# A change to a kernel

A Trainium2 kernel in raw Bass. Each change is traced through the code before it is run; then its result is given, and at the end why.

## The inputs

From the reference program:

~~~python
kernel_name = 'mk_prb_d1_jaxref_r4_2dd148'
~~~

The reference program's inputs, by name, type and shape:

~~~text
L0_attn_x: float32 [4, 1024, 256]
L0_attn_Wq: float32 [256, 256]
L0_attn_bq: float32 [256]
L0_attn_Wk: float32 [256, 256]
L0_attn_bk: float32 [256]
L0_attn_Wv: float32 [256, 256]
L0_attn_bv: float32 [256]
L0_attn_Wo: float32 [256, 256]
L0_attn_bo: float32 [256]
L0_ffn_router_w: float32 [16, 256]
L0_ffn_router_b: float32 [16]
L0_ffn_w1: float32 [1024, 256]
L0_ffn_b1: float32 [1024]
L0_ffn_w2: float32 [256, 1024]
L0_ffn_b2: float32 [256]
~~~

## The kernel

This version passes the check below. Parts that the changes do not touch are left out, as marked.

~~~python
from contextlib import ExitStack
import numpy as np
import concourse.bass as bass
from concourse import mybir
F32 = mybir.dt.float32
BF16 = mybir.dt.bfloat16
I32 = mybir.dt.int32
ALU = mybir.AluOpType
ACT = mybir.ActivationFunctionType
AX = mybir.AxisListType
P = 128
B, T, D = 4, 1024, 256
H, HD = 16, 16
F, NBLK, TOPK = 1024, 16, 4
NT = T // P
KB = D // P
FB = F // P
GH = 4
NG = H // GH
HALF = 512
QT = T // NG
VW = 2 * HD
# ... lines 23 to 25 left out
SROWS = KROWS + NPIECE
Q_PIECE = (0, 1, 2, 0, 1, 0)
K_PIECE = (0, 0, 0, 1, 1, 2)
BIG = 1e30
LOWEST = -3e38
EPS = 1e-5
# ... lines 32 to 38 stand in the diff
PROJ = [("proj", r, c) for r in range(4) for c in range(2)]
X_TURNS = [("xnT", u) for u in range(NT // 2)]
NEXT_ROW = {0: X_TURNS[0:2], 1: X_TURNS[2:4], 2: PROJ[0:1], 3: PROJ[1:2], 4: PROJ[2:3], 5: PROJ[3:4],
            7: PROJ[4:5], 8: PROJ[5:6], 9: PROJ[6:7], 10: PROJ[7:8]}
# ... lines 43 to 69 stand in the diff
DVE_FIRST, DVE_STEPS = 7, 31
# ... lines 71 to 81 stand in the diff
class Ring:
    def __init__(self, order, slots):
        self.order, self.slots, self.n = order, slots, 0
    def take(self, *what):
        assert self.order[self.n] == what, (self.order[self.n], what)
        self.n += 1
        return (self.n - 1) % self.slots, self.n - 1
    def end(self):
        assert self.n == len(self.order)
def block_kernel(nc, x, wqT, bq, wkT, bk, wvT, bv, woT, bo, rwT, rb, w1T, b1, w2T, b2,
                 cos_c, sin_c, ident_c, identb_c, tri_c, sel_c, piece_scratch, max_scratch, out):
    with ExitStack() as ctx:
        def sb(name, shape, dt=F32):
            return ctx.enter_context(nc.sbuf_tensor(name, shape, dt))
        def sem(name):
            return ctx.enter_context(nc.semaphore(name))
        s_bank = ctx.enter_context(nc.psum_tensor("s_bank", [P, S_SLOTS, HALF], F32))
        m_bank = ctx.enter_context(nc.psum_tensor("m_bank", [P, M_SLOTS, HALF], F32))
        o_bank = ctx.enter_context(nc.psum_tensor("o_bank", [P, 2, HALF], F32))
        x_sb = sb("x_sb", [P, NT, D])
        xnT = sb("xnT", [P, KB, T])
        yT = sb("yT", [P, KB, T])
        acc = sb("acc", [P, NT, D])
# ... lines 105 to 130 left out
        oT = sb("oT", [P, T])
        y_sb = sb("y_sb", [P, NT, D])
        unsel = sb("unsel", [P, NT, NBLK], BF16)
        unselT = sb("unselT", [P, T], BF16)
        logits = sb("logits", [P, NT, NBLK + TOPK])
# ... lines 136 to 145 left out
        mv = sb("mv", [P, NT, 2])
        rstd = sb("rstd", [P, NT])
        var = sb("var", [P, NT])
# ... lines 149 to 154 stand in the diff
        bias_in = sem("bias_in")
        wqk_in, wv_in, w1_in, w2_in, wo_in = (sem(n) for n in ("wqk_in", "wv_in", "w1_in", "w2_in", "wo_in"))
        mask_in = sem("mask_in")
        rope_in = sem("rope_in")
        ones_set = sem("ones_set")
        pad_set = sem("pad_set")
        ln_step = sem("ln_step")
        xn_ready = sem("xn_ready")
        acc_ready = sem("acc_ready")
        s_fill = sem("s_fill")
# ... lines 165 to 170 stand in the diff
        roped = sem("roped")
        high_done = sem("high_done")
        rest_done = sem("rest_done")
        mid_done = sem("mid_done")
        low_done = sem("low_done")
        pieces_out = [sem("pieces_out0"), sem("pieces_out1")]
        stacked = [sem("stacked0"), sem("stacked1")]
        unsel_ready = sem("unsel_ready")
        max_pcs = sem("max_pcs")
        max_out = sem("max_out")
        max_left = sem("max_left")
        max_rows = sem("max_rows")
        pv_done = sem("pv_done")
        o_out = sem("o_out")
        stored = sem("stored")
        x_rows = x.rearrange("(b t p) d -> b p t d", p=P, t=NT)
        out_rows = out.rearrange("(b t p) d -> b p t d", p=P, t=NT)
        scratch_out = max_scratch.rearrange("k (r n) -> (k r) n", n=P)
        def quarter(g):
            return slice(g * QT, (g + 1) * QT)
        def rope_pair(r):
            return rope_sb[:, r % 2, 0, :], rope_sb[:, r % 2, 1, :]
        block = ctx.enter_context(nc.Block())
        @block.sync
# ... lines 195 to 201 stand in the diff
            sp.dma_start(bqk_sb[:, 0, :], bq).then_inc(bqk_in, 16)
            sp.dma_start(bqk_sb[:, 1, :], bk).then_inc(bqk_in, 16)
            sp.dma_start(cos_sb[:], cos_c).then_inc(rope_in, 16)
            sp.dma_start(sin_sb[:], sin_c).then_inc(rope_in, 16)
            sp.dma_start(wv_sb[:, :, 0:D], wvT.rearrange("(k p) n -> p k n", p=P)).then_inc(wv_in, 16)
            sp.dma_start(wv_sb[:, :, D:D + NBLK], rwT.rearrange("(k p) n -> p k n", p=P)).then_inc(wv_in, 16)
# ... lines 208 to 218 left out
            def store_pieces(row, r):
                sp.wait_ge(low_done, row * 4 + r + 1)
                if r == 0:
                    for stack in stacked:
                        sp.nop(nofuse=True)
                        sp.wait_ge(stack, row * 2 * STACK_INC + BASE)
                sp.dma_start(piece_scratch[r], pieces[:, r % 2, :, :]).then_inc(pieces_out[r // 2], 16)
            def load_stacks(row, g, groups_done):
                mb = g // 2
                sp.wait_ge(pieces_out[mb], row * 32 + 32 + BASE)
                sp.nop(nofuse=True)
                if groups_done is not None:
                    sp.wait_ge(pv_done, groups_done * NU + BASE)
                for qk, stack, order in ((0, q_st, Q_PIECE), (1, k_st, K_PIECE)):
                    heads = piece_scratch[2 * mb + qk, (g % 2) * GH * HD:(g % 2 + 1) * GH * HD]
                    heads = heads.rearrange("(c d) k n -> k d c n", d=HD)
                    for t in range(NTERM):
                        sp.dma_start(stack[t * HD:(t + 1) * HD, g % 2, :, :],
                                     heads[order[t]]).then_inc(stacked[g % 2], 16)
            for r in range(2):
                store_pieces(0, r)
# ... lines 240 to 270 stand in the diff
                pool.wait_ge(turned, row * 4 + r + 1)
                if r == 0:
                    pool.wait_ge(rope_in, 32)
                _, y2 = rope_pair(r)
                nc.gpsimd.tensor_tensor(y2, y2, sin_sb[:], ALU.mult).then_inc(sin_done, 1)
            def low_piece(row, r):
                pool.wait_ge(mid_done, row * 4 + r + 1)
# ... lines 278 to 280 left out
            def rope_all(row):
                rope_sin(row, 0)
                rope_sin(row, 1)
                low_piece(row, 0)
                low_piece(row, 1)
                rope_sin(row, 2)
                rope_sin(row, 3)
                low_piece(row, 2)
                low_piece(row, 3)
            def place_maxima(b, g):
                pool.wait_ge(m_out, m_count(b, ("maxT", g)))
                pool.nop(nofuse=True)
                pool.dma_start(scratch_out, max_pcT[:]).then_inc(max_out, 16)
                pool.wait_ge(max_out, (b * NG + g + 1) * 16)
                pool.sem_inc(max_left, 1)
                pool.wait_ge(pv_done, (b * NG + max(g - 1, 0)) * NU + BASE)
# ... lines 297 to 299 left out
            pool.sem_inc(max_left, BASE)
            nc.gpsimd.memset(unselT[:], 0.0).then_inc(ones_set, 1)
            nc.gpsimd.memset(v_sb[:, :, :, HD:VW], 1.0).then_inc(ones_set, 1)
            pool.wait_ge(ones_set, 2)
            nc.gpsimd.memset(k_st[KROWS:P, :, :, :], 1.0).then_inc(ones_set, 1)
            pool.wait_ge(ones_set, 3)
            rope_all(0)
# ... lines 307 to 320 stand in the diff
            act.sem_inc(o_out, BASE)
            def bank_of(ring, count, *what):
                slot, n = ring.take(*what)
                act.wait_ge(s_fill, count + n + 1)
                return s_bank[:, slot, :]
            def high_piece(row, r):
                y, _ = rope_pair(r)
                act.wait_ge(roped, row * 4 + r + 1)
                if r == 2:
                    act.wait_ge(pieces_out[0], row * 32 + 32 + BASE)
                elif r == 0:
                    act.wait_ge(pieces_out[1], row * 32 + BASE)
                nc.scalar.activation(pieces[:, r % 2, 0, :], y, ACT.Copy).then_inc(high_done, 1)
            def mid_piece(row, r):
                _, y2 = rope_pair(r)
                act.wait_ge(rest_done, row * 4 + r + 1)
                nc.scalar.activation(pieces[:, r % 2, 1, :], y2, ACT.Copy).then_inc(mid_done, 1)
            def take_v(t, bank):
                nc.scalar.activation(v_sb[:, t, :, 0:HD], bank[:, 0:D].rearrange("p (h d) -> p h d", h=H),
                                     ACT.Copy).then_inc(s_out, 1)
            first = Ring(S_FIRST, S_SLOTS)
            for r in range(2):
                high_piece(0, r)
                mid_piece(0, r)
                act.wait_ge(ones_set, 2)
                for t in range(r * NT // 2, (r + 1) * NT // 2):
                    take_v(t, bank_of(first, 0, "v", t))
            for r in range(2, 4):
# ... lines 349 to 360 stand in the diff
                        for i in range(2):
                            m = 2 * u + i
                            last = nc.scalar.activation(hT[:, m, :], bank[:, i * QT:(i + 1) * QT], ACT.Relu,
                                                        bias=b1_sb[:, m:m + 1])
                        last.then_inc(s_out, 1)
                def take_o(g, c):
                    act.wait_ge(pv_done, b * NG * NU + g * NU + (4 if c == 0 else NU) + BASE)
                    nc.scalar.activation(oT[:, c * HALF:(c + 1) * HALF], o_bank[:, c, :],
                                         ACT.Copy).then_inc(o_out, 1)
                def exps(g, k):
                    c, j = UNITS[k]
                    w = (c + 1) * HALF - max(c * HALF, j * P)
                    act.wait_ge(pv_done, b * NG * NU + max(g * NU + k - P_SLOTS + 1, 0) + BASE)
                    for h in range(GH):
                        nc.scalar.activation(probs[:, k % P_SLOTS, h, 0:w], filled("score", g, k, h)[:, 0:w], ACT.Exp,
                                             scale=SCALE).then_inc(s_out, 1)
                act.wait_ge(bias_in, 16 * 5)
                hidden(0)
                hidden(1)
                for g in range(NG):
                    if g in (1, 3):
# ... lines 382 to 406 stand in the diff
            pe.sem_inc(pv_done, BASE)
            def s_bank_free(ring, count, *what):
                slot, n = ring.take(*what)
                pe.wait_ge(s_out, count + max(n - S_SLOTS + 1, 0) + BASE)
                return s_bank[:, slot, :]
            def turn_x(u, bank):
                for k in range(KB):
                    for i in range(2):
                        at = (2 * k + i) * P
                        last = nc.tensor.transpose(bank[:, at:at + P], x_sb[:, 2 * u + i, k * P:(k + 1) * P], ident[:])
                last.then_inc(m_fill, 1)
            def project(r, c, k, bank):
                mb, w = r // 2, (wq_sb, wk_sb)[r % 2]
                last = nc.tensor.matmul(bank, w[:, k, mb * P:(mb + 1) * P],
                                        xnT[:, k, c * HALF:(c + 1) * HALF], start=(k == 0), stop=(k == KB - 1))
                if k == KB - 1:
                    last.then_inc(m_fill, 1)
            def route(bank):
                for t in range(NT):
                    for k in range(KB):
                        last = nc.tensor.matmul(bank[:, t * NBLK:(t + 1) * NBLK], xnT[:, k, t * P:(t + 1) * P],
                                                wv_sb[:, k, D:D + NBLK], start=(k == 0), stop=(k == KB - 1))
                last.then_inc(m_fill, 1)
            def values(t, bank):
                for k in range(KB):
                    last = nc.tensor.matmul(bank[:, 0:D], xnT[:, k, t * P:(t + 1) * P], wv_sb[:, k, 0:D],
                                            start=(k == 0), stop=(k == KB - 1))
                last.then_inc(s_fill, 1)
            def turn_unselected(row, bank):
                pe.wait_ge(unsel_ready, row + 1)
                for t in range(NT):
                    last = nc.tensor.transpose(bank.bitcast(BF16)[0:NBLK, t * P:(t + 1) * P], unsel[:, t, :], identb[:])
                last.then_inc(m_fill, 1)
            def m_bank_free(ring, count, *what):
                slot, n = ring.take(*what)
                pe.wait_ge(m_out, count + max(n - M_SLOTS + 1, 0) + BASE)
# ... lines 443 to 449 left out
            pe.wait_ge(m_out, NT // 2 + BASE)
            for r in range(4):
# ... lines 452 to 455 left out
                if r == 1:
                    pe.wait_ge(wv_in, 32)
                    route(m_bank_free(mfirst, 0, "logits"))
                    for t in range(NT):
                        values(t, s_bank_free(sfirst, 0, "v", t))
            pe.wait_ge(mask_in, 48)
            turn_unselected(0, m_bank_free(mfirst, 0, "unselT"))
            pe.wait_ge(w1_in, 16)
            pe.wait_ge(w2_in, 16)
            pe.wait_ge(ones_set, 3)
# ... lines 466 to 478 stand in the diff
                        o = bank[:, i * QT:(i + 1) * QT]
# ... lines 480 to 499 stand in the diff
                    for n in range(first, end):
                        h, (i, c, w) = n % GH, MAXU[n // GH]
                        bank = m_free("max", g, n)
                        nc.tensor.matmul(bank[:, 0:w], q_st[0:KROWS, g % 2, h, i * P:(i + 1) * P],
                                         k_st[0:KROWS, g % 2, h, c * HALF:c * HALF + w],
                                         start=True, stop=True).then_inc(m_fill, 1)
                def turn_maxima(g, bank):
                    pe.wait_ge(max_pcs, b * NG + g + 1)
                    nc.tensor.transpose(bank.bitcast(BF16)[0:NPIECE * GH * NT, 0:P],
                                        max_pc[:].rearrange("p k r -> p (k r)"), identb[:]).then_inc(m_fill, 1)
                def turn_o(g, c):
                    pe.wait_ge(o_out, b * 2 * NG + 2 * g + c + 1 + BASE)
                    bank = m_free("oT", g, c)
                    for t in range(4):
                        last = nc.tensor.transpose(bank[:, t * P:(t + 1) * P],
                                                   oT[:, c * HALF + t * P:c * HALF + (t + 1) * P], ident[:])
                    last.then_inc(m_fill, 1)
                def scores(g, k, h):
                    c, j = UNITS[k]
                    q0 = max(c * HALF, j * P)
                    w = (c + 1) * HALF - q0
                    bank = s_free("score", g, k, h)
                    last = nc.tensor.matmul(bank[:, 0:w], k_st[0:SROWS, g % 2, h, j * P:(j + 1) * P],
                                            q_st[0:SROWS, g % 2, h, q0:q0 + w], start=True, stop=not diagonal(c, j))
                    if diagonal(c, j):
                        last = nc.tensor.matmul(bank[:, 0:P], tri_k, identb[:], start=False, stop=True)
                    last.then_inc(s_fill, 1)
                def pv(g, k):
# ... lines 528 to 533 stand in the diff
                        last = nc.tensor.matmul(o_bank[h * VW:(h + 1) * VW, c, q0:HALF], v_sb[:, j, g * GH + h, :],
# ... lines 535 to 565 stand in the diff
                                max_units(g + 1, k * GH + h, k * GH + h + 1)
                            if next_row and next_row[0][0][0] == "xnT":
                                what = next_row.pop(0)[0]
                                if h % 2 == 0:
                                    pe.wait_ge(xn_ready, (b + 1) * NT + 2 * what[1] + 2)
                                    turn_x(what[1], m_free(*what))
                            elif next_row and h % 2 == 1:
                                what, s = next_row.pop(0)
                                if what == ("proj", 0, 0) and s == 0:
                                    pe.wait_ge(m_out, m_count(b, ("xnT", NT // 2 - 1)))
# ... lines 576 to 584 stand in the diff
                        pv(g, k)
                ffn_tile(3, 0, m_free("ffn", 3, 0))
# ... lines 587 to 595 stand in the diff
                    bank = s_free("yT", u)
                    for t in range(4):
# ... lines 598 to 605 stand in the diff
                    for i in range(2):
                        t = 2 * u + i
                        for k in range(KB):
# ... lines 609 to 624 stand in the diff
                done = row * LN_STEPS + NT
                dve.wait_ge(ln_step, done)
                plain()
                def next_step(ins):
                    nonlocal done
                    ins.then_inc(ln_step, 1)
                    done = done + 1
                    dve.wait_ge(ln_step, done)
                for t in range(NT):
                    nc.vector.bn_aggr(mv[:, t, :], stats[:, t, :]).then_inc(ln_step, 1)
                done = done + NT
                dve.wait_ge(ln_step, done)
# ... lines 637 to 646 left out
            def ln_apply():
                for t in range(NT):
                    nc.vector.tensor_scalar(x_sb[:, t, :], x_sb[:, t, :], mv[:, t, 0:1], rstd[:, t:t + 1],
                                            ALU.subtract, ALU.mult).then_inc(xn_ready, 1)
# ... lines 651 to 654 left out
            def take_xnT(u, bank):
                t = slice(2 * u * P, 2 * (u + 1) * P)
                nc.vector.tensor_copy(xnT[:, :, t], bank.rearrange("p (k n) -> p k n", k=KB)).then_inc(m_out, 1)
            def take_projection(r, c, bank, low_count):
                mb, qk = r // 2, r % 2
# ... lines 660 to 669 left out
            def route(bank, count, link):
# ... lines 671 to 675 left out
                for t in range(NT):
                    last = nc.vector.max(top8[:, t, :], logits[:, t, 0:NBLK])
# ... lines 678 to 680 left out
                for t in range(NT):
                    last = nc.vector.match_replace(marked[:, t, :], top4[:, t, :], logits[:, t, :], -LOWEST)
# ... lines 683 to 685 left out
            def take_unselected(bank):
                nc.vector.tensor_copy(unselT[0:NBLK, :], bank.bitcast(BF16)[0:NBLK, :]).then_inc(m_out, 1)
            def rope_sum(row, r, link):
                y, y2 = rope_pair(r)
                if r == 0:
                    dve.wait_ge(rope_in, 32)
                dve.wait_ge(turned, row * 4 + r + 1)
                link(nc.vector.tensor_tensor(y, y, cos_sb[:], ALU.mult))
                dve.wait_ge(sin_done, row * 4 + r + 1)
                nc.vector.tensor_tensor(y, y, y2, ALU.add).then_inc(roped, 1)
            def rest(row, r):
                y, y2 = rope_pair(r)
                dve.wait_ge(high_done, row * 4 + r + 1)
                nc.vector.tensor_tensor(y2, y, pieces[:, r % 2, 0, :], ALU.subtract).then_inc(rest_done, 1)
# ... lines 700 to 706 left out
            first = Ring(M_FIRST, M_SLOTS)
# ... lines 708 to 730 left out
            route(bank, first.n + BASE, first_link)
# ... lines 732 to 734 left out
            for r in range(2, 4):
                rope_sum(0, r, first_link)
                rest(0, r)
            bank = first_filled("unselT")
            dve.wait_ge(ones_set, 1)
# ... lines 740 to 747 stand in the diff
                def link(ins):
                    steps[0] += 1
                    ins.then_inc(dve_step, 1)
                    dve.wait_ge(dve_step, b * DVE_STEPS + DVE_FIRST + steps[0])
                def max_units(g, first, end):
                    for n in range(first, end):
                        h, (i, c, w) = n % GH, MAXU[n // GH]
                        bank = filled("max", g, n)
                        to = part_max[:, g % 2, h, i, c:c + 1]
                        if c * HALF + w == (i + 1) * P:
                            plain()
                            ins = nc.vector.tensor_tensor_reduce(bank[:, 0:w], bank[:, 0:w], tri[:, HALF - w:HALF],
                                                                 1.0, LOWEST, ALU.add, ALU.max, to)
                        else:
                            ins = nc.vector.tensor_reduce(to, bank[:, 0:w], AX.X, ALU.max)
                        ins.then_inc(m_out, 1)
                def split_maxima(g):
                    dve.wait_ge(m_out, m_count(b, ("max", g, NMAX - 1)))
                    link(nc.vector.tensor_reduce(row_max[:], part_max[:, g % 2].rearrange("p h i c -> p (h i) c"),
                                                 AX.X, ALU.max))
                    link(nc.vector.tensor_scalar(max_pc[:, 0, :], row_max[:], -1.0, None, ALU.mult))
                    link(nc.vector.scalar_tensor_tensor(max_rest[:], row_max[:], -1.0, max_pc[:, 0, :],
                                                        ALU.mult, ALU.subtract))
                    link(nc.vector.tensor_copy(max_pc[:, 1, :], max_rest[:]))
                    nc.vector.tensor_tensor(max_pc[:, 2, :], max_rest[:], max_pc[:, 1, :],
                                            ALU.subtract).then_inc(max_pcs, 1)
                def copy_maxima(g):
                    bank = filled("maxT", g)
# ... lines 776 to 785 stand in the diff
                    o = y_sb[:, 4 * c:4 * c + 4, g * GH * HD:(g + 1) * GH * HD].rearrange("p t (h d) -> p t h d", h=GH)
                    nc.vector.tensor_tensor(o, bank[:, :, :, 0:HD],
                                            recip[:, c, :, :, None].broadcast_to([P, 4, GH, HD]),
                                            ALU.mult).then_inc(m_out, 1)
                def next_half(r, c):
# ... lines 791 to 800 stand in the diff
                    copy_maxima(g)
# ... lines 802 to 853 stand in the diff
    angle = (np.arange(1, T + 1, dtype=np.float32)[:, None] * theta[None, :]).astype(np.float64)
    lane = np.arange(P) % (HD // 2)
    sign = np.where(np.arange(P) % HD < HD // 2, -1.0, 1.0)
    cos = np.cos(angle).T[lane].astype(np.float32)
    sin = (np.sin(angle).T[lane] * sign[:, None]).astype(np.float32)
    tri = np.zeros((P, HALF), np.float32)
    tri[:, HALF - P:] = np.where(np.arange(P)[None, :] > np.arange(P)[:, None], -BIG, 0.0)
    sel = np.zeros((P, FB, P), np.float32)
# ... lines 862 to 890 left out
~~~

## The check

Each version is built for the chip and then run in the instruction-level simulator with its race detector on. The run must end, and the outputs must be finite and agree with the reference within bounds. A version can fail by a data race, a semaphore race, a deadlock, NaN or inf, wrong values, a read of memory that it has not written, or a refusal by the build. The simulator fills memory that was never written with NaN and refuses most reads of bytes that still belong to an earlier tile.

## Change 1, to the kernel above

~~~diff
--- before.py
+++ after.py
@@ -32,7 +32,8 @@
 SCALE = 1.0 / float(HD) ** 0.5
 UNITS = [(c, j) for c in range(2) for j in range(NT) if j * P < (c + 1) * HALF]
 NU = len(UNITS)
-MAXU = [(i, c, min(HALF, (i + 1) * P - c * HALF)) for i in range(NT) for c in range(2) if c * HALF < (i + 1) * P]
+ALL_MAXU = [(i, c, min(HALF, (i + 1) * P - c * HALF)) for i in range(NT) for c in range(2) if c * HALF < (i + 1) * P]
+MAXU = [ALL_MAXU[n] for n in (2, 1, 3, 7, 4, 6, 8, 10, 11, 9, 0, 5)]
 NMAX = GH * len(MAXU)
 S_SLOTS, M_SLOTS, P_SLOTS = 3, 3, 3
 LAG = 2
@@ -43,27 +44,26 @@
 S_FIRST = [("v", t) for t in range(NT)]
 M_FIRST = X_TURNS + PROJ[0:4] + [("logits",)] + PROJ[4:8] + [("unselT",)]
 S_ORDER = [("hidden", q, u) for q in range(2) for u in range(FB // 2)]
-M_ORDER = [("max", 0, n) for n in range(16)]
-for _i in range(2):
-    M_ORDER += [("ffn", 0, _i)] + [("max", 0, n) for n in range(16 + 8 * _i, 24 + 8 * _i)]
-M_ORDER += [("max", 0, n) for n in range(32, NMAX)]
+M_ORDER = [("max", 0, n) for n in range(NMAX)]
 for _g in range(NG):
     M_ORDER += [("maxT", _g)]
     if _g in (0, 2):
         M_ORDER += [("ffn", 1 + _g // 2, i) for i in range(2)]
     else:
         S_ORDER += [("hidden", 2 + _g // 2, u) for u in range(FB // 2)]
+    if _g:
+        M_ORDER += [("oT", _g - 1, c) for c in range(2)]
     for _k in range(NU):
         S_ORDER += [("score", _g, _k, h) for h in range(GH)]
         if _g + 1 < NG:
             M_ORDER += [("max", _g + 1, n) for n in range(_k * GH, (_k + 1) * GH)]
         else:
             M_ORDER += NEXT_ROW.get(_k, [])
-        if _k == 3 and _g:
-            M_ORDER += [("oT", _g - 1, c) for c in range(2)]
 S_ORDER += [("v", t) for t in range(4)] + [("yT", u) for u in range(4)] + [("v", t) for t in range(4, NT)]
 M_ORDER += [("ffn", 3, 0), ("oT", 3, 0), ("oT", 3, 1), ("ffn", 3, 1), ("logits",)]
 M_ORDER += [("out", u) for u in range(NT // 2)] + [("unselT",)]
+S_LAST = [what for what in S_ORDER if what[0] != "v"]
+M_LAST = [what for what in M_ORDER if what[0] not in ("xnT", "proj", "logits", "unselT")]
 N_S, N_M = len(S_ORDER), len(M_ORDER)
 STACK_INC = 16 * 2 * NTERM
 BASE = 1
@@ -71,11 +71,17 @@
 RSQRT_MAGIC = float(0x5F3759DF)
 NEWTON = 4
 LN_STEPS = 2 * NT + 3 + 3 * NEWTON
+def is_last(b):
+    return isinstance(b, int) and b == B - 1
+def s_order(b):
+    return S_LAST if is_last(b) else S_ORDER
+def m_order(b):
+    return M_LAST if is_last(b) else M_ORDER
 def s_count(b, what=None):
-    n = S_ORDER.index(what) + 1 if what else 0
+    n = s_order(b).index(what) + 1 if what else 0
     return b * N_S + len(S_FIRST) + n + BASE
 def m_count(b, what=None):
-    n = M_ORDER.index(what) + 1 if what else 0
+    n = m_order(b).index(what) + 1 if what else 0
     return b * N_M + len(M_FIRST) + n + BASE
 def diagonal(c, j):
     return j * P >= c * HALF
@@ -149,6 +155,7 @@
         guess = sb("guess", [P, NT], I32)
         square = sb("square", [P, NT])
         x_in = sem("x_in")
+        x_half_in = sem("x_half_in")
         acc_in = sem("acc_in")
         ident_in = sem("ident_in")
         bqk_in = sem("bqk_in")
@@ -165,6 +172,8 @@
         s_out = sem("s_out")
         m_fill = sem("m_fill")
         m_out = sem("m_out")
+        quarter_fill = sem("quarter_fill")
+        quarter_out = sem("quarter_out")
         dve_step = sem("dve_step")
         turned = sem("turned")
         sin_done = sem("sin_done")
@@ -195,7 +204,9 @@
         def _(sp):
             for count in (stored, *pieces_out, *stacked):
                 sp.sem_inc(count, BASE)
-            sp.dma_start(x_sb[:], x_rows[0]).then_inc(x_in, 16)
+            for h in range(2):
+                t = slice(h * NT // 2, (h + 1) * NT // 2)
+                sp.dma_start(x_sb[:, t, :], x_rows[0][:, t, :]).then_inc((x_half_in, x_in)[h], 16)
             sp.dma_start(ident[:], ident_c).then_inc(ident_in, 16)
             sp.dma_start(wq_sb[:], wqT.rearrange("(k p) n -> p k n", p=P)).then_inc(wqk_in, 16)
             sp.dma_start(wk_sb[:], wkT.rearrange("(k p) n -> p k n", p=P)).then_inc(wqk_in, 16)
@@ -240,31 +251,36 @@
             load_stacks(0, 0, None)
             for r in range(2, 4):
                 store_pieces(0, r)
-            with sp.Fori(0, B) as b:
+            def batch_row(b):
                 sp.wait_ge(stored, b * 32 + BASE)
                 sp.nop(nofuse=True)
                 sp.dma_start(acc[:], x_rows[b]).then_inc(acc_in, 16)
                 load_stacks(b, 1, b * NG)
-                sp.wait_ge(m_out, m_count(b))
-                sp.nop(nofuse=True)
-                sp.dma_start(x_sb[:], x_rows[(b + 1) % B]).then_inc(x_in, 16)
+                if not is_last(b):
+                    sp.wait_ge(m_out, m_count(b))
+                    sp.nop(nofuse=True)
+                    sp.dma_start(x_sb[:], x_rows[b + 1]).then_inc(x_in, 16)
                 load_stacks(b, 2, b * NG + 1)
                 load_stacks(b, 3, b * NG + 2)
-                for r in range(2):
-                    store_pieces(b + 1, r)
-                load_stacks(b + 1, 0, b * NG + 3)
-                for r in range(2, 4):
-                    store_pieces(b + 1, r)
+                if not is_last(b):
+                    for r in range(2):
+                        store_pieces(b + 1, r)
+                    load_stacks(b + 1, 0, b * NG + 3)
+                    for r in range(2, 4):
+                        store_pieces(b + 1, r)
                 for h in range(2):
                     sp.wait_ge(m_out, m_count(b, ("out", 2 * h + 1)))
                     sp.nop(nofuse=True)
                     t = slice(h * NT // 2, (h + 1) * NT // 2)
                     sp.dma_start(out_rows[b, :, t, :], acc[:, t, :]).then_inc(stored, 16)
+            with sp.Fori(0, B - 1) as b:
+                batch_row(b)
+            batch_row(B - 1)
             sp.wait_ge(stored, B * 32 + BASE)
-            sp.wait_ge(x_in, 16 * (B + 1))
-            for mb in range(2):
-                sp.wait_ge(pieces_out[mb], 32 * (B + 1) + BASE)
-            sp.wait_ge(stacked[0], (2 * B + 1) * STACK_INC + BASE)
+            sp.wait_ge(x_in, B * 16)
+            for half in range(2):
+                sp.wait_ge(pieces_out[half], B * 32 + BASE)
+                sp.wait_ge(stacked[half], 2 * B * STACK_INC + BASE)
         @block.gpsimd
         def _(pool):
             def rope_sin(row, r):
@@ -307,14 +323,18 @@
             pool.wait_ge(low_done, 4)
             pool.wait_ge(bias_in, 16 * 5)
             nc.gpsimd.tensor_tensor(bo_sb[:], bo_sb[:], b2_sb[:], ALU.add).then_inc(ones_set, 1)
-            with pool.Fori(0, B) as b:
+            def batch_row(b):
                 pool.wait_ge(ones_set, 4)
                 pool.wait_ge(acc_in, b * 16 + 16)
                 nc.gpsimd.tensor_tensor(acc[:], acc[:], bo_sb[:, None, :].broadcast_to([P, NT, D]),
                                         ALU.add).then_inc(acc_ready, 1)
                 for g in range(NG):
                     place_maxima(b, g)
-                rope_all(b + 1)
+                if not is_last(b):
+                    rope_all(b + 1)
+            with pool.Fori(0, B - 1) as b:
+                batch_row(b)
+            batch_row(B - 1)
         @block.scalar
         def _(act):
             act.sem_inc(s_out, BASE)
@@ -349,12 +369,14 @@
                 high_piece(0, r)
                 mid_piece(0, r)
             first.end()
-            with act.Fori(0, B) as b:
-                ring = Ring(S_ORDER, S_SLOTS)
+            def batch_row(b):
+                ring = Ring(s_order(b), S_SLOTS)
                 def filled(*what):
                     return bank_of(ring, b * N_S + len(S_FIRST), *what)
                 def hidden(q):
-                    if q:
+                    if q == 1:
+                        act.wait_ge(quarter_fill, b * 2 + 2)
+                    elif q:
                         act.wait_ge(m_fill, m_count(b, ("ffn", q - 1, 1)))
                     for u in range(FB // 2):
                         bank = filled("hidden", q, u)
@@ -382,25 +404,30 @@
                         hidden(2 + g // 2)
                     for k in range(NU):
                         exps(g, k)
-                        if g == NG - 1 and k in (5, 7, 10):
+                        if g == NG - 1 and k in (5, 7, 10) and not is_last(b):
                             high_piece(b + 1, (5, 7, 10).index(k))
-                        if g == NG - 1 and k in (6, 8, 11):
+                        if g == NG - 1 and k in (6, 8, 11) and not is_last(b):
                             mid_piece(b + 1, (6, 8, 11).index(k))
                         if k == 6:
                             take_o(g, 0)
                     take_o(g, 1)
-                act.wait_ge(pv_done, (b + 1) * NG * NU + BASE)
-                for t in range(4):
-                    take_v(t, filled("v", t))
-                high_piece(b + 1, 3)
+                if not is_last(b):
+                    act.wait_ge(pv_done, (b + 1) * NG * NU + BASE)
+                    for t in range(4):
+                        take_v(t, filled("v", t))
+                    high_piece(b + 1, 3)
                 for u in range(4):
                     kb, h = u // 2, u % 2
                     nc.scalar.activation(yT[:, kb, h * HALF:(h + 1) * HALF], filled("yT", u), ACT.Identity,
                                          bias=bv_sb[:, kb:kb + 1]).then_inc(s_out, 1)
-                for t in range(4, NT):
-                    take_v(t, filled("v", t))
-                mid_piece(b + 1, 3)
+                if not is_last(b):
+                    for t in range(4, NT):
+                        take_v(t, filled("v", t))
+                    mid_piece(b + 1, 3)
                 ring.end()
+            with act.Fori(0, B - 1) as b:
+                batch_row(b)
+            batch_row(B - 1)
         @block.tensor
         def _(pe):
             pe.sem_inc(m_fill, BASE)
@@ -466,13 +493,21 @@
             pe.wait_ge(wo_in, 16)
             sfirst.end()
             mfirst.end()
-            with pe.Fori(0, B) as b:
-                sring, mring = Ring(S_ORDER, S_SLOTS), Ring(M_ORDER, M_SLOTS)
+            def batch_row(b, stacks_late=False):
+                sring, mring = Ring(s_order(b), S_SLOTS), Ring(m_order(b), M_SLOTS)
                 def s_free(*what):
                     return s_bank_free(sring, b * N_S + len(S_FIRST), *what)
                 def m_free(*what):
                     return m_bank_free(mring, b * N_M + len(M_FIRST), *what)
-                def hidden_unit(q, u, max_at=None):
+                def first_maxima(first, end, steps):
+                    at = iter(range(steps))
+                    def some():
+                        n = next(at)
+                        max_units(0, first + n * (end - first) // steps, first + (n + 1) * (end - first) // steps)
+                    return some
+                def nothing():
+                    pass
+                def hidden_unit(q, u, between=nothing):
                     bank = s_free("hidden", q, u)
                     for i in range(2):
                         m = 2 * u + i
@@ -480,20 +515,20 @@
                         for k in range(KB):
                             nc.tensor.matmul(o, w1_sb[:, k, m * P:(m + 1) * P], xnT[:, k, quarter(q)],
                                              start=(k == 0), stop=False)
-                            if max_at is not None:
-                                max_units(0, max_at + 2 * i + k, max_at + 2 * i + k + 1)
+                            between()
                         if q == 0 and u == 0 and i == 0:
                             pe.wait_ge(m_out, m_count(b))
                         last = nc.tensor.matmul(o, sel[:, m, :], unselT[:, quarter(q)], start=False, stop=True)
                     last.then_inc(s_fill, 1)
-                def ffn_tile(q, i, bank, k0=0, k1=FB):
-                    if k0 == 0 and i == 0:
-                        pe.wait_ge(s_out, s_count(b, ("hidden", q, FB // 2 - 1)))
+                def ffn_tile(q, i, bank, k0=0, k1=FB, between=nothing):
                     for k in range(k0, k1):
+                        if i == 0 and k % 2 == 0:
+                            pe.wait_ge(s_out, s_count(b, ("hidden", q, k // 2)))
                         last = nc.tensor.matmul(bank[:, 0:D], hT[:, k, i * P:(i + 1) * P], w2_sb[:, k, :],
                                                 start=(k == 0), stop=(k == FB - 1))
+                        between()
                     if k1 == FB:
-                        last.then_inc(m_fill, 1)
+                        last.then_inc(quarter_fill if q == 0 else m_fill, 1)
                 def max_units(g, first, end):
                     if first == 0:
                         pe.wait_ge(stacked[g % 2], (b * 2 + g // 2 + 1) * STACK_INC + BASE)
@@ -528,6 +563,8 @@
                     c, j = UNITS[k]
                     q0 = max(c * HALF, j * P) - c * HALF
                     pe.wait_ge(s_out, s_count(b, ("score", g, k, GH - 1)))
+                    if g == 0 and j == 0:
+                        pe.wait_ge(quarter_out, b * 2 + 2)
                     if j == 0:
                         pe.wait_ge(o_out, b * 2 * NG + max(2 * g - 1 + c, 0) + BASE)
                     for h in range(GH):
@@ -535,31 +572,37 @@
                                                 probs[:, k % P_SLOTS, h, 0:HALF - q0], start=(j == 0),
                                                 stop=(j == 4 * c + 3), tile_position=(0, h * VW))
                     last.then_inc(pv_done, 1)
+                between = nothing if stacks_late else first_maxima(0, 16, 4 * 4)
                 for u in range(4):
-                    hidden_unit(0, u, 4 * u)
+                    hidden_unit(0, u, between)
+                between = first_maxima(0, 24, 2 * FB) if stacks_late else first_maxima(16, 32, 2 * FB)
+                pe.wait_ge(o_out, b * 2 * NG + BASE)
                 for i in range(2):
-                    ffn_tile(0, i, m_free("ffn", 0, i))
-                    max_units(0, 16 + 8 * i, 24 + 8 * i)
+                    ffn_tile(0, i, o_bank[:, i, :], between=between)
+                between = first_maxima(24 if stacks_late else 32, NMAX, 4 * 4)
                 for u in range(4):
-                    hidden_unit(1, u, 32 + 4 * u)
+                    hidden_unit(1, u, between)
                 for g in range(NG):
                     if g in (0, 2):
                         q = 1 + g // 2
                         turn_bank, tile0 = m_free("maxT", g), m_free("ffn", q, 0)
-                        ffn_tile(q, 0, tile0, 0, 4)
+                        ffn_tile(q, 0, tile0, 0, 3)
                         turn_maxima(g, turn_bank)
-                        ffn_tile(q, 0, tile0, 4, FB)
+                        ffn_tile(q, 0, tile0, 3, FB)
                         ffn_tile(q, 1, m_free("ffn", q, 1))
                     else:
                         q = 2 + g // 2
                         hidden_unit(q, 0)
-                        hidden_unit(q, 1)
                         turn_maxima(g, m_free("maxT", g))
-                        hidden_unit(q, 2)
-                        hidden_unit(q, 3)
+                        for u in range(1, 4):
+                            hidden_unit(q, u)
+                    if g:
+                        turn_o(g - 1, 0)
+                        turn_o(g - 1, 1)
                     pe.wait_ge(max_rows, (b * NG + g + 1) * 16)
                     for k in range(NU):
-                        next_row = [(what, s) for what in NEXT_ROW.get(k, []) for s in range(2)] if g == NG - 1 else []
+                        work = NEXT_ROW.get(k, []) if g == NG - 1 and not is_last(b) else []
+                        next_row = [(what, s) for what in work for s in range(2)]
                         for h in range(GH):
                             scores(g, k, h)
                             if g + 1 < NG:
@@ -576,9 +619,6 @@
                                 if s == 0:
                                     bank = m_free(*what)
                                 project(*what[1:], s, bank)
-                        if k == 3 and g:
-                            turn_o(g - 1, 0)
-                            turn_o(g - 1, 1)
                         if k >= LAG:
                             pv(g, k - LAG)
                     for k in range(NU - LAG, NU):
@@ -587,9 +627,10 @@
                 turn_o(3, 0)
                 turn_o(3, 1)
                 ffn_tile(3, 1, m_free("ffn", 3, 1))
-                route(m_free("logits"))
-                for t in range(4):
-                    values(t, s_free("v", t))
+                if not is_last(b):
+                    route(m_free("logits"))
+                    for t in range(4):
+                        values(t, s_free("v", t))
                 pe.wait_ge(m_out, m_count(b, ("oT", 3, 1)))
                 for u in range(4):
                     kb, h = u // 2, u % 2
@@ -598,8 +639,9 @@
                         last = nc.tensor.transpose(bank[:, t * P:(t + 1) * P],
                                                    y_sb[:, 4 * h + t, kb * P:(kb + 1) * P], ident[:])
                     last.then_inc(s_fill, 1)
-                for t in range(4, NT):
-                    values(t, s_free("v", t))
+                if not is_last(b):
+                    for t in range(4, NT):
+                        values(t, s_free("v", t))
                 pe.wait_ge(s_out, s_count(b, ("yT", 3)))
                 for u in range(NT // 2):
                     bank = m_free("out", u)
@@ -609,16 +651,24 @@
                             last = nc.tensor.matmul(bank[:, i * D:(i + 1) * D], yT[:, k, t * P:(t + 1) * P],
                                                     wo_sb[:, k, :], start=(k == 0), stop=(k == KB - 1))
                     last.then_inc(m_fill, 1)
-                turn_unselected(b + 1, m_free("unselT"))
+                if not is_last(b):
+                    turn_unselected(b + 1, m_free("unselT"))
                 sring.end()
                 mring.end()
+            batch_row(0, stacks_late=True)
+            with pe.Fori(1, B - 1) as b:
+                batch_row(b)
+            batch_row(B - 1)
         @block.vector
         def _(dve):
             dve.sem_inc(m_out, BASE)
             def plain():
                 dve.nop(nofuse=True)
             def ln_stats(row, t):
-                if t == 0:
+                first = isinstance(row, int)
+                if first and t == 0:
+                    dve.wait_ge(x_half_in, 16)
+                elif t == (NT // 2 if first else 0):
                     dve.wait_ge(x_in, row * 16 + 16)
                 nc.vector.bn_stats(stats[:, t, :], x_sb[:, t, :]).then_inc(ln_step, 1)
             def ln_factors(row):
@@ -740,8 +790,8 @@
             take_unselected(bank)
             first.end()
             assert first_steps[0] == DVE_FIRST, first_steps[0]
-            with dve.Fori(0, B) as b:
-                ring = Ring(M_ORDER, M_SLOTS)
+            def batch_row(b):
+                ring = Ring(m_order(b), M_SLOTS)
                 steps = [0]
                 def filled(*what):
                     return bank_of(ring, b * N_M + len(M_FIRST), *what)
@@ -776,10 +826,14 @@
                     dve.wait_ge(max_left, b * NG + g + BASE)
                     nc.vector.tensor_copy(max_pcT[:], bank.bitcast(BF16)[0:NPIECE * GH * NT, 0:P]).then_inc(m_out, 1)
                 def add_ffn(q, i):
-                    bank = filled("ffn", q, i)
                     t = 2 * q + i
+                    if q == 0:
+                        dve.wait_ge(quarter_fill, b * 2 + i + 1)
+                        bank, done = o_bank[:, i, :], quarter_out
+                    else:
+                        bank, done = filled("ffn", q, i), m_out
                     dve.wait_ge(acc_ready, b + 1)
-                    nc.vector.tensor_tensor(acc[:, t, :], acc[:, t, :], bank[:, 0:D], ALU.add).then_inc(m_out, 1)
+                    nc.vector.tensor_tensor(acc[:, t, :], acc[:, t, :], bank[:, 0:D], ALU.add).then_inc(done, 1)
                 def normalise(g, c):
                     bank = filled("oT", g, c).rearrange("p (t h v) -> p t h v", t=4, h=GH)
                     link(nc.vector.reciprocal(recip[:, c], bank[:, :, :, HD]))
@@ -791,10 +845,10 @@
                     take_projection(r, c, filled("proj", r, c), (b + 1) * 4 + r - 1)
                     if c == 1:
                         turn_halves(r, m_count(b, ("proj", r, 1)))
-                max_units(0, 0, 16)
-                for i in range(2):
-                    add_ffn(0, i)
-                    max_units(0, 16 + 8 * i, 24 + 8 * i)
+                max_units(0, 0, 24)
+                add_ffn(0, 0)
+                max_units(0, 24, 32)
+                add_ffn(0, 1)
                 max_units(0, 32, NMAX)
                 for g in range(NG):
                     split_maxima(g)
@@ -802,52 +856,56 @@
                     if g in (0, 2):
                         add_ffn(1 + g // 2, 0)
                         add_ffn(1 + g // 2, 1)
-                    if g == NG - 1:
-                        break
-                    for k in range(NU):
+                    if g:
+                        normalise(g - 1, 0)
+                        normalise(g - 1, 1)
+                    for k in range(NU if g + 1 < NG else 0):
                         max_units(g + 1, k * GH, (k + 1) * GH)
-                        if k == 3 and g:
-                            normalise(g - 1, 0)
-                            normalise(g - 1, 1)
-                        if g == NG - 2 and k < NT:
-                            ln_stats(b + 1, k)
-                        if g == NG - 2 and k == NT:
-                            ln_factors(b + 1)
-                ln_apply()
-                for u in range(NT // 2):
-                    take_xnT(u, filled("xnT", u))
-                next_half(0, 0)
-                next_half(0, 1)
-                normalise(2, 0)
-                normalise(2, 1)
-                next_half(1, 0)
-                rope_sum(b + 1, 0, link)
-                next_half(1, 1)
-                rest(b + 1, 0)
-                rope_sum(b + 1, 1, link)
-                next_half(2, 0)
-                rest(b + 1, 1)
-                next_half(2, 1)
-                next_half(3, 0)
-                rope_sum(b + 1, 2, link)
-                next_half(3, 1)
-                rest(b + 1, 2)
-                rope_sum(b + 1, 3, link)
+                        if g == NG - 2 and not is_last(b):
+                            if k < NT:
+                                ln_stats(b + 1, k)
+                            elif k == NT:
+                                ln_factors(b + 1)
+                if not is_last(b):
+                    ln_apply()
+                    for u in range(NT // 2):
+                        take_xnT(u, filled("xnT", u))
+                    next_half(0, 0)
+                    next_half(0, 1)
+                    next_half(1, 0)
+                    rope_sum(b + 1, 0, link)
+                    next_half(1, 1)
+                    rest(b + 1, 0)
+                    rope_sum(b + 1, 1, link)
+                    next_half(2, 0)
+                    rest(b + 1, 1)
+                    next_half(2, 1)
+                    next_half(3, 0)
+                    rope_sum(b + 1, 2, link)
+                    next_half(3, 1)
+                    rest(b + 1, 2)
+                    rope_sum(b + 1, 3, link)
                 add_ffn(3, 0)
                 normalise(3, 0)
                 normalise(3, 1)
                 add_ffn(3, 1)
-                bank = filled("logits")
-                route(bank, m_count(b, ("logits",)), link)
-                rest(b + 1, 3)
-                dve.wait_ge(m_out, m_count(b, ("logits",)))
+                if not is_last(b):
+                    bank = filled("logits")
+                    route(bank, m_count(b, ("logits",)), link)
+                    rest(b + 1, 3)
+                dve.wait_ge(m_out, m_count(b, ("ffn", 3, 1)))
+                dve.wait_ge(quarter_out, b * 2 + 2)
                 for u in range(NT // 2):
                     bank = filled("out", u)
                     nc.vector.tensor_tensor(acc[:, 2 * u:2 * u + 2, :], acc[:, 2 * u:2 * u + 2, :],
                                             bank.rearrange("p (i n) -> p i n", i=2), ALU.add).then_inc(m_out, 1)
-                take_unselected(filled("unselT"))
+                if not is_last(b):
+                    take_unselected(filled("unselT"))
+                    assert steps[0] == DVE_STEPS, steps[0]
                 ring.end()
-                assert steps[0] == DVE_STEPS, steps[0]
+            with dve.Fori(0, B - 1) as b:
+                batch_row(b)
+            batch_row(B - 1)
 def constants():
     theta = np.power(np.float32(2500), (np.float32(-2.0) * np.arange(HD // 2, dtype=np.float32) / np.float32(HD)),
                      dtype=np.float32)
~~~

### Trace

1. The diff in order.
 - `MAXU` becomes a permutation of `ALL_MAXU`.
 - `M_ORDER` loses `("ffn", 0, i)`, and `("oT", g-1, c)` moves before group g's score loop.
 - `S_LAST` and `M_LAST` are added, and `s_count`/`m_count` choose by `is_last`.
 - New semaphores are `x_half_in`, `quarter_fill`, `quarter_out`.
 - SP: first load of `x_sb` in two halves, row 3 peeled, new final waits.
 - Pool, ACT: row 3 peeled; `hidden(1)` waits on `quarter_fill`.
 - PE: rows 0 and 3 peeled; quarter 0 of the FFN goes to `o_bank`; maxima are interleaved through `between`; FFN waits are per pair of k; `turn_o` moves.
 - DVE: `ln_stats` waits, `add_ffn(0, i)` from `o_bank`, `normalise` moved, row 3 peeled.

2. Is the permutation complete? `ALL_MAXU` has 4 entries for i=0..3 and 8 for i=4..7, so 12. The list (2,1,3,7,4,6,8,10,11,9,0,5) holds each of 0..11 once. NMAX stays 48. The diagonal test `c * HALF + w == (i + 1) * P` uses the tuple itself: (5,1,256) gives 768 = 768. `split_maxima` waits for unit 47, and DVE's `m_out` increments come in program order on a strict FIFO engine. Closed.

3. Do the `between` iterators run out at the right trip? Hidden: 4 u × 2 i × KB 2 = 16 calls, against `4 * 4`. FFN: 2 tiles × 8 k = 16, against `2 * FB`.
 - Row 0: none in hidden(0), 0..24 in the FFN, 24..48 in hidden(1). Trip 0 is 0..1, trip 1 is 1..3, trip 15 is 22..24. Only trip 0 has `first == 0`, so the `stacked` wait is met before unit 0.
 - Rows 1 to 3: 0..16, 16..32, 32..48.
 Each follows the ring order 0..47. In `ffn_tile`, `last` still names the k=7 matmul when `then_inc` is attached, although `between()` has emitted later matmuls. The FFN result needs exactly that matmul. Closed.

4. Can DVE and PE block each other in the first maxima? DVE takes 0..24, then `add_ffn(0, 0)`, then 24..32, then `add_ffn(0, 1)`. A PE max unit n needs DVE done with n-3.
 - Row 0: tile 0 needs units up to 11, tile 1 up to 23. DVE is inside its first 24, so all drain, and both `quarter_fill` increments arrive. Units 24 on wait only for units 21 on, which DVE can take once both increments have arrived.
 - Rows 1 to 3: tile 0 carries 16..23, tile 1 carries 24..31. DVE reaches `add_ffn(0, 0)` after unit 23, and tile 0's last matmul precedes unit 23, so DVE goes on to 24.
 ACT's `hidden(1)` waits for `b * 2 + 2`, met by tile 1, which depends only on hidden(0). No cycle.

5. Is `o_bank` safe as the FFN target? Before the tiles, `pe.wait_ge(o_out, b * 2 * NG + BASE)` covers all eight `take_o` of each earlier row: row 1 needs 9, row 3 needs 25. DVE reads bank i after `quarter_fill >= b*2+i+1`: row 0 has 1 and 2, row 3 has 7 and 8. While DVE reads bank 0, PE writes bank 1, a separate bank, so no `PSUM_COLLISION`. The next PE write is pv at g=0, j=0, behind `pe.wait_ge(quarter_out, b * 2 + 2)`; the first pv is UNITS[0]=(0,0), so it guards both banks. Accumulation: the tile's k=0 has `start=True`, and interleaved maxima go to `m_bank`. The Trainium skill's PSUM page says a first matmul clears bits only for its own bank and quadrants, so no open group is cleared. pv at j=0 starts again in each head's 32-partition quadrant. Closed.

6. Is `hT` read only after it is written, and not overwritten early? `ffn_tile` waits at i=0, k=0,2,4,6 for hidden(q, k//2), which writes m=2u and 2u+1. The split at 3 leaves k=3 covered by the wait at k=2, and k=4 waits anew. Tile i=1 follows all four. hidden(1) overwrites after `quarter_fill` reaches 2b+2; hidden(2) and hidden(3) wait on `m_fill` for ffn 1 and 2, both still in `M_ORDER`. Row b+1's hidden(0) waits for an `s_fill` whose matmul is issued after ffn(3,1), and matmuls complete in program order. Closed.

7. Does the moved `turn_o` match the rings? For g=1 PE takes maxT, oT, oT; for g=2 maxT, ffn, ffn, oT, oT. DVE takes copy_maxima, the FFN adds, then `normalise` in the same order. For g=3 oT 2 precedes xnT, and DVE does `normalise(2, c)` before `ln_apply`. PE's wait for `o_out` needs `take_o(g-1, 1)`, which ACT issues right after the exps of g-1 and which needs pv already issued. ACT's `take_o(g, 0)` overwrites `oT` only after pv of group g, issued after `turn_o(g-1)`. No cycle and no overwrite.

8. Do the counts survive peeling? `N_S` and `N_M` are full lengths, and only rows 0..2 precede a base, so b=3 starts at 3·N_M + len(M_FIRST) + BASE. `M_LAST` after group 3 is ffn(3,0), oT, oT, ffn(3,1), out×4; PE and DVE follow it. `S_LAST` ends with yT×4 and ACT matches. `m_free` at n=0..2 waits for all prior takes, so restarting at slot 0 is sound even though N_M need not divide by 3. PE's row 0 is an int, but `is_last(0)` is false. DVE links: 16 in split_maxima, 8 normalise, 4 rope; with 3 in route, whose lines are left out, that is 31, as the unchanged constant requires.

9. SP: `x_in` gets 16 from the second half and 16 in each of rows 0..2, 64 = `B * 16`; row b+1 waits for `(b+1)*16+16`, met by the load in row b. On row 0 DVE waits for `x_half_in` at t=0 and `x_in` at t=4, matching slices 0..3 and 4..7; the caller is left out, but an int row selects this branch. `pieces_out` gets 32 per row, 128 in all. `stacked[0]` gets g=0 and g=2 of four rows, 8·STACK_INC, and `stacked[1]` the same: `2 * B`. The row 3 load of g=0 comes in row 2. The `x_sb` reload waits `m_count(b)`, past all xnT takes of row b.

10. Is `acc` ordered at the end? Out adds now wait for `m_out` through ffn(3,1) and `quarter_out >= 2b+2`, which together cover tiles 2..7 and 0,1. Dropping the logits wait loses nothing, since route does not write `acc` by any printed line. `add_ffn(0, i)` still waits for `acc_ready`.

11. Row 3 without next-row work: ACT issues no high or mid pieces, Pool no `rope_all`, SP no store, DVE no rope, so each omitted producer loses its consumer too. PE's yT still waits for oT(3,1), and `turn_unselected` goes with `take_unselected`.

12. No fault is found. The riskiest new access is the quarter-0 FFN write and DVE read in `o_bank`, closed by the `o_out` wait before it and `pe.wait_ge(quarter_out, b * 2 + 2)` after it. What remains is risk in left-out lines and in attaching an increment to an earlier matmul. The forecast is a pass.

Verdict before the run: it passes the check (chance of passing: 86 in 100).

### Result

The version passed the check.

## Why change 1 passed

A near version failed with a semaphore race:

~~~text
SemaphoreRace: DVE (I-7825) waits for semaphore $100 x_in >= 16, which can be met by SP (I-57) (incremented it to 16) and also by SP (I-58) (incremented it to 32): on hardware the wait may pass after either.
~~~

From that version to this one:

~~~diff
--- before.py
+++ after.py
@@ -156,4 +156,5 @@
         square = sb("square", [P, NT])
         x_in = sem("x_in")
+        x_half_in = sem("x_half_in")
         acc_in = sem("acc_in")
         ident_in = sem("ident_in")
@@ -206,5 +207,5 @@
             for h in range(2):
                 t = slice(h * NT // 2, (h + 1) * NT // 2)
-                sp.dma_start(x_sb[:, t, :], x_rows[0][:, t, :]).then_inc(x_in, 16)
+                sp.dma_start(x_sb[:, t, :], x_rows[0][:, t, :]).then_inc((x_half_in, x_in)[h], 16)
             sp.dma_start(ident[:], ident_c).then_inc(ident_in, 16)
             sp.dma_start(wq_sb[:], wqT.rearrange("(k p) n -> p k n", p=P)).then_inc(wqk_in, 16)
@@ -277,5 +278,5 @@
             batch_row(B - 1)
             sp.wait_ge(stored, B * 32 + BASE)
-            sp.wait_ge(x_in, 16 * (B + 1))
+            sp.wait_ge(x_in, B * 16)
             for half in range(2):
                 sp.wait_ge(pieces_out[half], B * 32 + BASE)
@@ -665,8 +666,9 @@
                 dve.nop(nofuse=True)
             def ln_stats(row, t):
-                if t == 0:
-                    dve.wait_ge(x_in, 16 if isinstance(row, int) else row * 16 + 32)
-                elif t == NT // 2 and isinstance(row, int):
-                    dve.wait_ge(x_in, 32)
+                first = isinstance(row, int)
+                if first and t == 0:
+                    dve.wait_ge(x_half_in, 16)
+                elif t == (NT // 2 if first else 0):
+                    dve.wait_ge(x_in, row * 16 + 16)
                 nc.vector.bn_stats(stats[:, t, :], x_sb[:, t, :]).then_inc(ln_step, 1)
             def ln_factors(row):
~~~

The place most easily broken is the split first load of `x_sb`: two DMAs are issued with no wait between them. `.then_inc((x_half_in, x_in)[h], 16)` gives each half its own semaphore, so `dve.wait_ge(x_half_in, 16)` can be met only by the half holding tiles 0 to 3, and row 0's wait at `t == NT // 2`, for 16 on `x_in`, only by the other half. The next increment of `x_in` comes after SP's wait on `m_out` for `m_count(0)`, which DVE reaches only after its row 0 statistics.

The near version put both halves on `x_in` and waited for 16 at tile 0. Its message names that wait, met by I-57 or by I-58. The rule comes from the message: a wait that either of two unordered increments can meet is a race. The Trainium skill's DMA page gives the chip's reason: DMAs spread over engines that finish independently, and with two in flight on one semaphore the later one's early completions can fill the count. `bn_stats` could then read rows that have not landed (not run on a chip).

The trace in hindsight. The forecast was right. Step 9 decided the risky place: it paired `x_half_in` with tiles 0..3 and `x_in` with 4..7, but it checked totals and never asked whether another increment could meet either wait. Step 12 ranked `o_bank` as riskiest instead.

Step 4 is false in "tile 0 needs units up to 11, tile 1 up to 23": `between()` follows each matmul, so in row 0 tile 0's last matmul comes after units 0..9 and tile 1's after 0..21. Both lie inside DVE's first 24, so its conclusion stands. Its "which depends only on hidden(0)" is also too narrow: tile 1 is issued behind the `o_out` wait and the interleaved maxima, whose ring slots wait for DVE; both are met, so there is still no cycle.

Step 8 took route's three links as a supposition, and step 9 inferred the branch of `ln_stats` because its row 0 caller is not printed. The run settles for the checker step 12's doubt over an increment on an earlier matmul.

To carry over. When one DMA load is split into pieces that are waited for separately, check for each wait which increments can meet it. Two DMAs in flight on one semaphore make the lower count ambiguous, even when all totals agree.
